# Layer norm, gated decaying scan and mixture-of-experts over four token batches

A Trainium2 kernel in Tile, and a series of changes to it. Each change is traced through the code, then its result is given.

For each batch of 1024 tokens `batch_row` traces four `states` and four `queries` products and then four `gates` products on the tensor engine; each multiplies a weight tile of tag `"w"` with the batch's seven blocks of tag `"quarter"` (after batch 0 the part with `B21` is done by `inner_steps` at even `m`, for two products at once), and its last step is traced inside the next product through `left`. Meanwhile `prep` normalises the next batch into the DRAM tile `rows`, `load_turned` reads it back transposed, and batches after the first reload weight sums from `wsum` and, into `inside` of the one-slot tag `"x2"`, from `wsum2`. Conflicting accesses to one tile keep their traced order, other ready work may be reordered, and a load given to `tc.keep_in_program_order` stays behind the `nc.sync` DMA traced last before it. The Trainium skill's page "SBUF — State Buffer" gives about 208 KiB usable per partition; the tiles that live together in the other pools take at least 134 KiB (five of 12 KiB in `three`, two `"w"` tiles of 14, six lines of 4, and 22 in `one`, `scratch` and `small`), which leaves room for nine quarter blocks of 8 KiB: seven of one batch and two of the next.

## The inputs

The reference program's inputs, by name, type and shape:

~~~text
L0_attn_x: float32 [4, 1024, 1024]
L0_attn_Wq: float32 [1024, 1024]
L0_attn_Wv: float32 [1024, 1024]
L0_attn_Wg: float32 [1024, 1024]
L0_attn_Wo: float32 [1024, 1024]
L0_attn_beta: float32 [16]
L0_attn_ln_g: float32 [1024]
L0_attn_ln_b: float32 [1024]
L0_ffn_router_w: float32 [64, 1024]
L0_ffn_w1: float32 [64, 384, 1024]
L0_ffn_v1: float32 [64, 384, 1024]
L0_ffn_w2: float32 [64, 384, 1024]
~~~

## The kernel

This version passes the check below. Parts that the changes do not touch are left out, as marked.

~~~python
from itertools import islice
from contextlib import ExitStack, contextmanager
import concourse.bass as bass
import concourse.tile as tile
from concourse import mybir
from concourse._compat import with_exitstack
from concourse.masks import make_identity
F32 = mybir.dt.float32
I32 = mybir.dt.int32
AF = mybir.ActivationFunctionType
ALU = mybir.AluOpType
AX = mybir.AxisListType
PSUM = bass.MemoryType.PSUM
DRAM = bass.MemoryType.DRAM
P = 128
B, S, D = 4, 1024, 1024
NTOK = B * S
KD = D // P
KH = KD // 2
SH = S // 2
NM = SH // P
E, K, F, C = 64, 8, 384, 128
KF = F // P
TH = P // 2
Q = 32
NQ = P // Q
DQ = D // NQ
NROW = NTOK + C
EPS = 1e-5
WARM = 4
EXP_MIN = -87.3
TAKEN = -1.0e30
NSLOT = 7
NIN = 5
KQ, SQ = KH // 2, SH // 2
NWT = 4
BLOCKS = ((0, 0), (1, 0), (1, 1), (0, 1))
H0, H1 = slice(0, SH), slice(SH, S)
ORDERED = [mybir.EngineType.PE, mybir.EngineType.DVE, mybir.EngineType.Activation]
def left_sums(eng, t, pin=lambda ins: None):
    pin(eng.tensor_tensor(t[:, 4], t[:, 3], t[:, 2], ALU.add))
    eng.tensor_tensor(t[:, 5], t[:, 4], t[:, 0], ALU.subtract)
    eng.tensor_tensor(t[:, 3], t[:, 0], t[:, 3], ALU.subtract)
    eng.tensor_tensor(t[:, 6], t[:, 1], t[:, 5], ALU.subtract)
def right_sums(eng, blocks, new, keep=False):
    t3 = blocks["T3"] = new("T3")
    eng.tensor_tensor(t3, blocks["B22"], blocks["B12"], ALU.subtract)
    yield
    b12 = blocks["B12"] if keep else blocks.pop("B12")
    t1 = blocks["T1"] = new("T1") if keep else b12
    eng.tensor_tensor(t1, b12, blocks["B11"], ALU.subtract)
    yield
    t2 = blocks["T2"] = new("T2")
    eng.tensor_tensor(t2, blocks["B22"], t1, ALU.subtract)
    yield
    t4 = blocks["T4"] = new("T4")
    eng.tensor_tensor(t4, blocks["B21"], t2, ALU.subtract)
    yield
def load_block(nc, to, w, i, c0, n):
    nc.sync.dma_start(
        out=to, in_=w[i * SH : (i + 1) * SH, c0 : c0 + n].rearrange("(k p) n -> p k n", p=P)
    )
@contextmanager
def in_order(tc, engines=None):
    traced = tc.nc.cur_bb.bb.instructions
    begin = len(traced)
    yield
    last = {}
    for ins in list(traced[begin:]):
        if engines is not None and ins.engine not in engines:
            continue
        if ins.engine in last:
            tc.add_manual_dep(
                ins,
                last[ins.engine].name,
                mybir.DependencyInfo(mybir.DependencyClass.NoSync, mybir.DependencyReason.DATA),
                reason="in order",
            )
        last[ins.engine] = ins
class Pools:
    def __init__(self, ctx, tc):
        def pool(name, bufs, space=None):
            kw = {} if space is None else {"space": space}
            return ctx.enter_context(tc.tile_pool(name=name, bufs=bufs, **kw))
        self.one = pool("one", 1)
# ... lines 86 to 89 left out
        self.scratch = pool("scratch", 2)
        self.small = pool("small", 2)
        self.ps2 = pool("ps2", 2, PSUM)
        self.ps1 = pool("ps1", 1, PSUM)
    def x(self, name, second=False):
        return self.three.tile([P, 3, S], F32, tag="x2" if second else "x", bufs=1, name=name)
    def y(self, name):
        return self.three.tile([P, 3, S], F32, tag="y", name=name)
    def block(self, name):
        return self.quarter.tile([P, KH, SH], F32, tag="quarter", name=name)
    def bank(self, tag, shape, name):
        return (self.ps1 if tag in "tr" else self.ps2).tile(shape, F32, tag=tag, name=name)
def inner_steps(nc, pools, lhs, more, blocks, top, bottom, name):
    lefts = [lhs[:, 1, 0:KQ], lhs[:, 1, KQ:KH]] + [more[:, i] for i in range(NIN)]
    def acc(ps, slot, right, start=False):
        for k in range(KQ):
            nc.tensor.matmul(
                ps,
                lhsT=lefts[slot][:, k, :],
                rhs=blocks[right][:, k, :],
                start=start and k == 0,
                stop=k == KQ - 1,
                skip_group_check=True,
            )
    def add(to, ps):
        nc.vector.tensor_tensor(to, to, ps, ALU.add)
    q0, q1 = slice(0, SQ), slice(SQ, SH)
    a, c, b = (
# ... lines 118 to 137 left out
def steps(nc, pools, lhs, blocks, c11, c12, c22, then, name, begun=None, inner=None):
    def acc(ps, slot, right, start, stop):
        for k in range(KH):
            nc.tensor.matmul(
                ps,
                lhsT=lhs[:, slot, k, :],
                rhs=blocks[right][:, k, :],
                start=start and k == 0,
                stop=stop and k == KH - 1,
                skip_group_check=True,
            )
    def copied(ps, part):
        t = pools.scratch.tile([P, SH], F32, tag="sc", name=f"sc{part}_{name}")
        nc.scalar.copy(t, ps)
        return t
    a, b = begun if begun else (pools.bank("a", [P, SH], f"pa_{name}"), None)
    if not begun:
        acc(a, 0, "B11", True, True)
    s1 = copied(a, 1)
    yield
    if inner is not None:
        inner = iter(inner)
        next(inner, None)
    elif not begun:
        b = pools.bank("b", [P, SH], f"pb_{name}")
        acc(b, 1, "B21", True, True)
# ... lines 164 to 183 left out
    acc(a, 2, "T4", False, True)
    then(a)
def product(
    nc, pools, lhs, blocks, c11, c12, c22, then, before, name, late=None, begun=None, inner=None
):
    todo = steps(nc, pools, lhs, blocks, c11, c12, c22, then, name, begun, inner)
    next(todo)
    next(todo)
    if before is not None:
        before()
    for _ in range(3):
        next(todo)
    if late is not None:
        late()
    next(todo)
    return lambda: next(todo, None)
# ... lines 200 to 216 left out
):
    nc = tc.nc
    dram = ctx.enter_context(tc.tile_pool(name="dram", bufs=1, space=DRAM))
    rows = dram.tile([NROW, D], F32, name="rows")
    wtab = dram.tile([NROW, E], F32, name="wtab")
    gated = dram.tile([B, NM, P, 4, KH, P], F32, name="gated")
    wsum = dram.tile([3, NM, P, NSLOT, KH, P], F32, name="wsum")
    wsum2 = dram.tile([3, NM // 2, P, NIN, KQ, P], F32, name="wsum2")
    pools = Pools(ctx, tc)
    ident = pools.one.tile([P, P], F32, name="ident")
# ... lines 227 to 236 left out
):
    nc = tc.nc
    one, line, small = pools.one, pools.line, pools.small
    zero = line.tile([P, S], F32, tag="line", name="zero")
    nc.vector.memset(zero, 0.0)
    warm = pools.bank("c", [P, SH], "warm")
    def warmed():
        return nc.tensor.matmul(warm, lhsT=ident, rhs=zero[:, H0], start=True, stop=True)
    for _ in range(WARM):
        warmed()
    lam = one.tile([P, KD], F32, name="lam")
    nc.scalar.dma_start(out=lam, in_=beta)
    g_sb = one.tile([P, KD], F32, name="g_sb")
    nc.scalar.dma_start(out=g_sb, in_=ln_g)
    b_sb = one.tile([P, KD], F32, name="b_sb")
    nc.scalar.dma_start(out=b_sb, in_=ln_b)
    r_sb = one.tile([P, KD, E], F32, tag="tables", name="r_sb")
    eps = one.tile([P, 1], F32, name="eps")
    nc.gpsimd.memset(eps, EPS)
    root = one.tile([P, 1], F32, name="root")
    nc.scalar.activation(root, eps, AF.Sqrt)
    mean_w = one.tile([P, TH], F32, name="mean_w")
    nc.gpsimd.memset(mean_w, 1.0 / D)
    fold = one.tile([P, E], F32, name="fold")
    nc.vector.tensor_tensor(fold, ident[:, 0:E], ident[:, E : 2 * E], ALU.add)
    best = one.tile([E, C], F32, name="best")
# ... lines 263 to 268 left out
    def moments(t, mv, name):
        st = small.tile([P, 2, 6], F32, tag="st", name=f"st_{name}")
        for i in range(2):
            nc.vector.bn_stats(st[:, i, :], t[:, i * 512 : (i + 1) * 512])
        nc.vector.bn_aggr(mv, st)
    def normed(t, mv, rs, to=None):
        nc.vector.tensor_scalar(
            t if to is None else to, t, mv[:, 0:1], rs, ALU.subtract, ALU.mult
        )
    def by_quarter(t, order):
        return t.rearrange(f"p ({order} j) -> p q k j", q=NQ, k=KD)
    def turned(t, blocks, h, n, name, banks="tt"):
        for i in range(2):
            pt = pools.bank(banks[i], [P, KH, P], f"pt_{name}_{i}")
            for k in range(KH):
                c = i * KH + k
                nc.tensor.transpose(pt[:, k, :], t[:, c * P : (c + 1) * P], ident)
            nc.scalar.copy(blocks[f"B{i + 1}{h + 1}"][:, :, n * P : (n + 1) * P], pt)
    def prep_first():
        blocks = quarters[0] = {}
        for h in range(2):
            for i in range(2):
                blocks[f"B{i + 1}{h + 1}"] = pools.block(f"xT_0_{h}_{i}")
        groups = [pools.y(f"x_0_{g}") if g > 1 else pools.x(f"x_0_{g}", g == 1) for g in range(NM)]
        tiles = [xs[:, j, :] for xs in groups for j in range(2)]
        ws = [
            pools.left.tile([P, NSLOT, KH, P], F32, tag="w", name=f"w_0_{w}_0") for w in range(2)
        ]
        mv = one.tile([P, 2 * NM, 2], F32, name="mv_0")
        rs = one.tile([P, 2 * NM], F32, name="rs_0")
        tables = [mv[:, n, :] for n in range(2 * NM)]
        roots = [rs[:, n : n + 1] for n in range(2 * NM)]
        def load_x(n):
            nc.sync.dma_start(out=tiles[n], in_=x[n * P : (n + 1) * P, :])
        def load_w(w, slots):
            for slot in slots:
                i, o = BLOCKS[slot]
                load_block(nc, ws[w][:, slot], wvqg[w], i, o * SH, P)
        def root_of(n):
            nc.scalar.activation(roots[n], tables[n][:, 1:2], AF.Sqrt, bias=eps)
        def norm(n):
            nc.vector.reciprocal(roots[n], roots[n])
            normed(tiles[n], tables[n], roots[n])
        def turn(n):
            turned(tiles[n], blocks, n // NM, n % NM, f"0_{n}", "tr")
        def begin(w, half, slot):
# ... lines 315 to 318 left out
            for k in range(KH):
                nc.tensor.matmul(
                    banks[w, slot][:, cols],
                    lhsT=ws[w][:, slot, k, :],
                    rhs=blocks[("B11", "B21")[slot]][:, k, cols],
                    start=(half == 0 and k == 0),
                    stop=(k == KH - 1),
                    skip_group_check=True,
                )
        banks = {}
        then = {
            0: [warmed],
            1: [warmed, lambda: begin(0, 0, 0)],
            2: [lambda: begin(0, 0, 1)],
            3: [lambda: begin(1, 0, 0)],
            4: [lambda: begin(1, 0, 1)],
            5: [lambda: begin(0, 1, 0)],
            7: [lambda: begin(0, 1, 1), lambda: begin(1, 1, 0), lambda: begin(1, 1, 1)],
        }
        with in_order(tc):
# ... lines 339 to 345 left out
            load_x(7)
            nc.sync.dma_start(out=r_sb, in_=router)
            for w in range(2):
                load_w(w, (2, 3))
            for n in range(2):
                moments(tiles[n], tables[n], f"{n}")
                root_of(n)
                norm(n)
            for n in range(2 * NM):
                turn(n)
                if n + 2 < 2 * NM:
                    moments(tiles[n + 2], tables[n + 2], f"{n + 2}")
                    root_of(n + 2)
                if 0 < n and n + 1 < 2 * NM:
                    norm(n + 1)
                for work in then.get(n, ()):
                    work()
            nc.scalar.activation(lam, lam, AF.Sigmoid)
            left_sums(nc.vector, ws[0])
            sums(0)
            left_sums(nc.vector, ws[1])
            logits[0] = scored(0)
        logits[0] = by_token(0, logits[0])
        begun.update({w: (banks[w, 0], banks[w, 1]) for w in range(2)})
        for g, xs in enumerate(groups):
            later.append((2 * g * P, xs))
        for w in range(2):
            nc.gpsimd.dma_start(out=wsum[w, 0], in_=ws[w])
        return ws
    def prep(b, h):
        for g in range(NM // 2):
            xs = pools.x(f"x_{b}_{h}_{g}")
            mv = small.tile([P, 2, 2], F32, tag="mv", name=f"mv_{b}_{h}_{g}")
            r0 = b * S + h * SH + 2 * g * P
            for j in range(2):
                loaded = nc.sync.dma_start(
                    out=xs[:, j, :], in_=x[r0 + j * P : r0 + (j + 1) * P, :]
                )
                tc.keep_in_program_order(loaded)
                moments(xs[:, j, :], mv[:, j, :], f"{b}_{h}_{g}_{j}")
            rs = small.tile([P, 2], F32, tag="rs", name=f"rs_{b}_{h}_{g}")
            nc.scalar.activation(rs, mv[:, :, 1], AF.Sqrt, bias=eps)
            nc.vector.reciprocal(rs, rs)
            for j in range(2):
                to = xs[:, (2, 0)[j], :]
                normed(
                    by_quarter(xs[:, j, :], "k q"), mv[:, j, :], rs[:, j : j + 1],
                    by_quarter(to, "q k"),
                )
                nc.gpsimd.dma_start(out=rows[r0 + j * P : r0 + (j + 1) * P, :], in_=to)
    def load_turned(b, h):
        blocks = quarters.setdefault(b, {})
        for i in range(2):
            blocks[f"B{i + 1}{h + 1}"] = pools.block(f"xT_{b}_{h}_{i}")
        for g in range(NM // 2):
            xs = pools.x(f"xq_{b}_{h}_{g}")
            for j in range(2):
                n = 2 * g + j
                r0 = b * S + h * SH + n * P
                for q in range(NQ):
                    loaded = nc.sync.dma_start(
                        out=xs[q * Q : (q + 1) * Q, j, :].rearrange("i (r c) -> i r c", r=NQ),
                        in_=rows[r0 : r0 + P, q * DQ : (q + 1) * DQ].rearrange(
                            "(r i) c -> i r c", i=Q
                        ),
                    )
                    tc.keep_in_program_order(loaded)
                for i in range(2):
                    nc.vector.transpose(
                        blocks[f"B{i + 1}{h + 1}"][:, :, n * P : (n + 1) * P].rearrange(
                            "p k (r i) -> p k r i", i=Q
                        ),
                        xs[:, j, :].rearrange("p (r k j) -> p k r j", r=NQ, j=Q)[
                            :, i * KH : (i + 1) * KH
                        ],
                    )
    def store(r0, xs):
        for j in range(2):
            to = xs[:, (2, 0)[j], :]
            copied = nc.scalar.copy(by_quarter(to, "q k"), by_quarter(xs[:, j, :], "k q"))
            tc.keep_in_program_order(copied)
            nc.gpsimd.dma_start(out=rows[r0 + j * P : r0 + (j + 1) * P, :], in_=to)
    def scored(b):
        blocks = quarters[b]
        two = pools.bank("r", [P, SH], f"lg2_{b}")
        for k in reversed(range(KD)):
            for h in (1, 0):
                nc.tensor.matmul(
                    two[h * E : (h + 1) * E, :],
                    lhsT=r_sb[:, k, :],
                    rhs=blocks[f"B{k // KH + 1}{h + 1}"][:, k % KH, :],
                    start=(k == KD - 1),
                    stop=(k == 0),
                    tile_position=(0, h * E),
                )
        both = line.tile([P, SH], F32, tag="line", name=f"lgs_{b}")
        nc.scalar.copy(both, two)
        return both
    def by_token(b, both):
        lg = pools.bank("r", [P, NM, 2 * E], f"lg_{b}")
        for j in range(NM):
            nc.tensor.transpose(lg[:, j, :], both[:, j * P : (j + 1) * P], ident)
        return lg
    def route(b, lg):
# ... lines 450 to 452 left out
        mx = small.tile([P, n], F32, tag="mx", name=f"mx_{b}")
        nc.vector.tensor_reduce(mx, lg, AX.X, ALU.max)
        sh = line.tile(wide, F32, tag="line", name=f"sh_{b}")
        nc.vector.tensor_tensor(sh, lg, mx.unsqueeze(2).to_broadcast(wide), ALU.subtract)
        nc.vector.tensor_scalar(sh, sh, EXP_MIN, None, ALU.max)
        sel = small.tile(wide, F32, tag="sel", bufs=1, name=f"sel_{b}")
        for j in range(n):
            top = small.tile([P, K], F32, tag="top", name=f"top_{b}_{j}")
# ... lines 461 to 465 left out
        sm = small.tile([P, n], F32, tag="mx", name=f"sm_{b}")
        nc.vector.tensor_reduce(sm, sh, AX.X, ALU.add)
        nc.vector.reciprocal(sm, sm)
        nc.vector.tensor_tensor(sh, sh, sm.unsqueeze(2).to_broadcast(wide), ALU.mult)
        for h in range(2):
            r0 = b * S + h * SH
            nc.gpsimd.dma_start(
                out=wtab[r0 : r0 + SH, :].rearrange("(j p) e -> p j e", p=P),
                in_=sh.rearrange("p (j h) e -> p j h e", h=2)[:, :, h, :],
            )
        sels[b] = sel.rearrange("p (j h) e -> p j h e", h=2)
    def take(b):
        cur = one.tile([E, C + S], F32, tag="cur", name=f"cur_{b}")
        sT = pools.bank("r", [P, SH], f"sT_{b}")
        for j in range(NM):
            done = nc.tensor.transpose(
                sT[:, j * P : (j + 1) * P], sels[b][:, j].rearrange("p h e -> p (h e)"), ident
            )
            if j == 0:
                tc.keep_in_program_order(done)
        key = line.tile([P, SH], I32, tag="line", name=f"key_{b}")
        for h in range(2):
            part = slice(h * E, (h + 1) * E)
            nc.gpsimd.iota(key[part], pattern=[[-B, SH]], base=-B * h * SH, channel_multiplier=0)
            nc.vector.scalar_tensor_tensor(
                cur[:, C + h * SH : C + (h + 1) * SH],
                key[part],
                float(NTOK - b),
                sT[part],
                ALU.add,
                ALU.mult,
            )
        nc.vector.tensor_copy(cur[:, 0:C], best)
        for r in range(C // 8):
            eight = best[:, r * 8 : r * 8 + 8]
            nc.vector.max(eight, cur)
            if r < C // 8 - 1:
                nc.vector.match_replace(cur, eight, cur, 0.0)
            if r % 2 == 1:
                yield
    def sums(b):
        for _ in right_sums(
            nc.vector,
            quarters[b],
            lambda n: pools.block(f"x{n}_{b}"),
            keep=b == 0,
        ):
            pass
        if b > 0:
            (t,) = inside
            b21 = quarters[b]["B21"]
            blocks = {
                f"B{i + 1}{j + 1}": b21[:, i * KQ : (i + 1) * KQ, j * SQ : (j + 1) * SQ]
                for i in range(2)
                for j in range(2)
            }
            free = [
                t[:, (NIN + 2 * i) * KQ * P : (NIN + 2 * i + 2) * KQ * P].rearrange(
                    "p (k n) -> p k n", k=KQ
                )
                for i in range(3)
            ]
            for _ in right_sums(nc.vector, blocks, lambda n: free.pop()):
                pass
            quarters[b]["inner"] = blocks
    inside = []
    def inner_lefts():
        (t,) = inside
        return t[:, 0 : NIN * KQ * P].rearrange("p (s k i) -> p s k i", s=NIN, k=KQ)
    def inner_weights(w, pair):
        if not inside:
            inside.append(pools.x("inside", True).rearrange("p a b -> p (a b)"))
        (t,) = inside
        n = KH * 2 * P
        a = t[:, 0:n].rearrange("p (k n) -> p k n", k=KH)
        to = t[:, n : 2 * n].rearrange("p (s k i) -> p s k i", s=4, k=KQ)
        i, o = BLOCKS[1]
        load_block(nc, a, wvqg[w], i, o * SH + 2 * pair * P, 2 * P)
        a11, a12, a21, a22 = (
            a[:, k : k + KQ, c : c + P] for c in (0, P) for k in (0, KQ)
        )
        s3, s1, s2, s4 = (to[:, j] for j in range(4))
        add = nc.gpsimd.tensor_tensor
        add(s1, a21, a22, ALU.add)
        add(s2, s1, a11, ALU.subtract)
        add(s3, a11, a21, ALU.subtract)
        add(s4, a12, s2, ALU.subtract)
        nc.gpsimd.dma_start(out=wsum2[w, pair, :, 0], in_=a22)
        nc.gpsimd.dma_start(out=wsum2[w, pair, :, 1:], in_=to)
    def weights(b, w, m):
        if b == 0 and m == 0 and w in begun:
            return first[w]
        t = pools.left.tile([P, NSLOT, KH, P], F32, tag="w", name=f"w_{b}_{w}_{m}")
        if b == 0:
            for slot, (i, o) in enumerate(BLOCKS):
                load_block(nc, t[:, slot], wvqg[w], i, o * SH + m * P, P)
            left_sums(nc.gpsimd, t)
            nc.gpsimd.dma_start(out=wsum[w, m], in_=t)
        else:
            nc.sync.dma_start(out=t, in_=wsum[w, m])
            if m % 2 == 0:
                nc.sync.dma_start(out=inner_lefts(), in_=wsum2[w, m // 2])
        return t
    def scan(to, of, c, initial):
        decay = lam[:, c : c + 1].to_broadcast([P, to.shape[-1]])
        nc.vector.tensor_tensor_scan(to, decay, of, initial, ALU.mult, ALU.add)
    first = prep_first()
    def batch_row(b, left):
        place = {c: i for i, c in enumerate((0, 4, 1, 5, 2, 6, 3, 7))}
        ys = [pools.y(f"y_{b}_{i}") for i in range(3)]
        def y(c, cols=slice(0, S)):
            return ys[place[c] // 3][:, place[c] % 3, cols]
        mean = ys[2][:, 2, :]
        sum1 = one.tile([P, S], F32, tag="sum1", name=f"sum1_{b}")
        sum2 = one.tile([P, S], F32, tag="sum2", name=f"sum2_{b}")
# ... lines 581 to 583 left out
        def line_of(name, m):
            if (name, m) in kept:
                return kept.pop((name, m))
            return line.tile([P, S], F32, tag="line", name=f"{name}_{b}_{m}")
        def inner(m, lhs, top, name, bottom):
            if b == 0:
                return None
            if m % 2 == 1:
                return ()
            return inner_steps(
                nc, pools, lhs, inner_lefts(), quarters[b]["inner"], top, bottom(), f"{name}_{b}_{m}"
            )
        def ahead(name, m):
            t = kept[name, m + 1] = line_of(name, m + 1)
            return t[:, H0]
        def collect_waiting():
            while waiting:
                waiting.pop(0)()
        def all_channels(t, name):
# ... lines 603 to 612 left out
            return [
                (slice(i * TH, (i + 1) * TH), (H0, H1)[h], ps[h * TH : (h + 1) * TH])
                for h in range(2)
                for i in range(2)
            ]
        def states(m, left):
            lo = line_of("lo", m)
            hi = line.tile([P, S], F32, tag="line", name=f"hi_{b}_{m}")
            def then(c21):
                scan(lo, lo, m, 0.0)
                scan(hi[:, H0], c21, m + KH, 0.0)
                scan(hi[:, H1], hi[:, H1], m + KH, hi[:, SH - 1 : SH])
            w = weights(b, 0, m)
            left = product(
                nc, pools, w, quarters[b],
                lo[:, H0], lo[:, H1], hi[:, H1], then, left, f"v_{b}_{m}", collect_waiting,
                begun.get(0) if b == 0 and m == 0 else None,
                inner(m, w, lo[:, H0], "v", lambda: ahead("lo", m)),
            )
            return lo, hi, left
        def queries(m, lo, hi, left):
            def collect(c):
                add = (nc.vector if m == NM - 1 else nc.gpsimd).tensor_tensor
                add(sum1, y(0) if c == KH else sum1, y(c), ALU.add)
                away = line.tile([P, S], F32, tag="line", name=f"away_{b}_{c}")
                nc.vector.tensor_tensor(away, y(c), y(0), ALU.subtract)
                done = nc.scalar.activation(sum2 if c == KH else away, away, AF.Square)
                if m < NM - 1:
                    tc.keep_in_program_order(done)
                if c != KH:
                    add(sum2, sum2, away, ALU.add)
            def then(c21):
                nc.vector.tensor_tensor(y(m + KH, H0), c21, hi[:, H0], ALU.mult)
                nc.vector.tensor_tensor(y(m), y(m), lo, ALU.mult)
                nc.vector.tensor_tensor(y(m + KH, H1), y(m + KH, H1), hi[:, H1], ALU.mult)
                for c in (m, m + KH):
                    if c > 0:
                        waiting.append(lambda c=c: collect(c))
                if m == NM - 1:
                    collect_waiting()
            w = weights(b, 1, m)
            left = product(
                nc, pools, w, quarters[b],
                y(m, H0), y(m, H1), y(m + KH, H1), then, left, f"q_{b}_{m}", None,
                begun.get(1) if b == 0 and m == 0 else None,
                inner(m, w, y(m, H0), "q", lambda: y(m + 1, H0)),
            )
            return left
        def find_spread():
            off = line.tile([P, S], F32, tag="line", name=f"off_{b}")
            nc.vector.scalar_tensor_tensor(off, y(0), -float(KD), sum1, ALU.mult, ALU.add)
            for rows, cols, ps in all_channels(sum1, f"mean_{b}"):
                nc.scalar.copy(mean[rows, cols], ps)
            nc.vector.tensor_tensor(y(0), y(0), mean, ALU.subtract)
            nc.vector.scalar_tensor_tensor(off, y(0), 0.5 * KD, off, ALU.mult, ALU.add)
            nc.vector.tensor_tensor(off, off, y(0), ALU.mult)
            nc.vector.scalar_tensor_tensor(sum2, off, 2.0, sum2, ALU.mult, ALU.add)
            rstd = one.tile([P, S], F32, tag="sum1", name=f"rstd_{b}")
            for rows, cols, ps in all_channels(sum2, f"var_{b}"):
                nc.scalar.activation(rstd[rows, cols], ps, AF.Sqrt, bias=eps[rows])
            nc.vector.reciprocal(rstd, rstd)
            spread.append(rstd)
        def gates(m, w, left):
            lo = line_of("glo", m)
            hi = line.tile([P, S], F32, tag="line", name=f"ghi_{b}_{m}")
            def then(c21):
                (rstd,) = spread
                nc.scalar.activation(hi[:, H0], c21, AF.Silu)
                nc.scalar.activation(lo, lo, AF.Silu)
                nc.scalar.activation(hi[:, H1], hi[:, H1], AF.Silu)
                for i, (c, gate) in enumerate(((m, lo), (m + KH, hi))):
                    yc = y(c)
                    if c > 0:
                        nc.vector.tensor_tensor(yc, yc, mean, ALU.subtract)
                    nc.vector.scalar_tensor_tensor(
                        yc, yc, g_sb[:, c : c + 1], rstd, ALU.mult, ALU.mult
                    )
                    nc.vector.scalar_tensor_tensor(
                        yc, yc, b_sb[:, c : c + 1], gate, ALU.add, ALU.mult
                    )
                    for h in range(2):
                        slot = (0, 1)[i] if h == 0 else (3, 2)[i]
                        nc.gpsimd.dma_start(
                            out=gated[b, :, :, slot, m, :].rearrange("u p j -> p u j"),
                            in_=yc[:, h * SH : (h + 1) * SH].rearrange("p (u j) -> p u j", u=NM),
                        )
            return product(
                nc, pools, w, quarters[b],
                lo[:, H0], lo[:, H1], hi[:, H1], then, left, f"g_{b}_{m}",
                find_spread if m == 0 else None, None,
                inner(m, w, lo[:, H0], "g", lambda: ahead("glo", m)),
            )
        taking = take(b)
        for m in range(NM):
            lo, hi, left = states(m, left)
            if m == 0:
                route(b, logits[b])
            if b == 0 and m == 0:
                for tokens in later:
                    store(*tokens)
                for to in (rows[NTOK:NROW, :], wtab[NTOK:NROW, :], out[NTOK:NROW, :]):
                    tc.keep_in_program_order(
                        nc.gpsimd.dma_start(out=to, in_=zero[:, 0 : to.shape[1]])
                    )
            for _ in range((0, 2, 1, 1)[m]):
                next(taking)
            left = queries(m, lo, hi, left)
            next(taking)
            if b + 1 < B:
                if m == 1:
                    prep(b + 1, 0)
                elif m == 2:
                    load_turned(b + 1, 0)
            if m == NM - 1:
                tc.keep_in_program_order(
                    nc.sync.dma_start(
                        out=out[b * S : (b + 1) * S, :], in_=x[b * S : (b + 1) * S, :]
                    )
                )
        if b == B - 1:
            routed(*chosen())
        for m in range(NM):
            if m == 0 and b + 1 < B:
                prep(b + 1, 1)
            if m == NM - 1 and b + 1 < B:
                load_turned(b + 1, 1)
                logits[b + 1] = by_token(b + 1, scored(b + 1))
                sums(b + 1)
            w = weights(b, 2, m)
            if b == 0 and m < NM - 1:
                for pair in range(NM // 2):
                    inner_weights(m, pair)
            if m == NM - 1 and b == B - 1:
                turn_first()
            left = gates(m, w, left)
        return left
    def chosen():
        def numbers(name, op, value):
            t = small.tile([P, 1], I32, tag="n", name=f"{name}_i")
            nc.gpsimd.iota(t, pattern=[[0, 1]], base=0, channel_multiplier=1)
            if op is not None:
                nc.vector.tensor_scalar(t, t, value, None, op)
            f = one.tile([P, 1], F32, name=name)
            nc.vector.tensor_copy(f, t)
            return f
        def found(n, keys, spare, name):
            i = line.tile([P, 3, n], I32, tag="line", name=f"int_{name}")
            f = line.tile([P, 2, n], F32, tag="line", name=f"float_{name}")
            nc.vector.tensor_scalar(i[:, 0], keys, -1.0, float(NTOK), ALU.mult, ALU.add)
            nc.vector.tensor_scalar(
                i[:, 1], i[:, 0], B - 1, 10, ALU.bitwise_and, ALU.logical_shift_left
            )
            nc.vector.tensor_scalar(i[:, 2], i[:, 0], 2, None, ALU.logical_shift_right)
            nc.vector.tensor_tensor(f[:, 0], i[:, 1], i[:, 2], ALU.add)
            spare(f[:, 1], keys)
            nc.vector.tensor_tensor(f[:, 0], f[:, 0], f[:, 1], ALU.add)
            return f[:, 0]
        kT = pools.bank("r", [P, E], "kT")
        nc.tensor.transpose(kT, best, ident[0:E, 0:E])
        slot = numbers("slot", None, 0)
        nc.vector.tensor_scalar(slot, slot, float(NTOK - NTOK // B), None, ALU.add)
        def spare(empty, keys):
            nc.vector.tensor_scalar(empty, keys, 0.0, slot, ALU.is_equal, ALU.mult)
        tables = one.tile([P, 1 + NQ, E], I32, tag="tables", name="tables")
        idx, part = tables[:, 0, :], tables[:, 1:, :]
        r_s = found(E, kT, spare, "s")
        nc.vector.tensor_copy(idx, r_s)
        wide = line.tile([E, NQ, NQ, Q], F32, tag="line", name="wide")
        nc.vector.tensor_copy(
            wide,
            best.rearrange("e (r i) -> e r i", i=Q).unsqueeze(2).to_broadcast([E, NQ, NQ, Q]),
        )
        kq = pools.bank("t", [P, NQ, E], "kq")
        for r in range(NQ):
            nc.tensor.transpose(
                kq[:, r, :], wide[:, r].rearrange("e q i -> e (q i)"), ident[0:E, 0:E]
            )
        inner = numbers("inner", ALU.bitwise_and, Q - 1)
        nc.vector.tensor_scalar(inner, inner, float(NTOK - NTOK // B), None, ALU.add)
        def spare_part(empty, keys):
            for r in range(NQ):
                to = small.tile([P, 1], F32, tag="mx", name=f"inner_{r}")
                nc.vector.tensor_scalar(to, inner, float(r * Q), None, ALU.add)
                cols = slice(r * E, (r + 1) * E)
                nc.vector.tensor_scalar(
                    empty[:, cols], keys[:, cols], 0.0, to, ALU.is_equal, ALU.mult
                )
        r_q = found(NQ * E, kq.rearrange("p r e -> p (r e)"), spare_part, "q")
        quad = numbers("quad", ALU.logical_shift_right, 5)
        nc.vector.tensor_scalar(
            part.rearrange("p r e -> p (r e)"), r_q, float(NQ), quad, ALU.mult, ALU.add
        )
        return idx, part
# ... lines 806 to 809 left out
class Experts:
    def __init__(self, tc, pools, ident, rows, wtab, gated, wo, w1, v1, w2, out):
        self.tc, self.nc, self.pools, self.ident = tc, tc.nc, pools, ident
        self.rows, self.wtab, self.gated = rows, wtab, gated
        self.wo, self.ws, self.out = wo, ((w1, KD), (v1, KD), (w2, KF)), out
        self.weights, self.xTs, self.wo_b, self.slots, self.xg = {}, {}, {}, {}, None
    def load(self, e, n):
        if e >= E:
            return
        pools, (w, k) = self.pools, self.ws[n]
        pair, second = max(e - 2, 0) // 2, e % 2
        if n == 1 or n == 0 and not second:
            slot = n, second
        elif n == 0:
            slot = pair % 2
        else:
            slot = 1 if e < 2 else (pair + 1 - second) % 2
        if slot not in self.slots:
            name = f"w{n}_{e}"
            t = pools.x(name, n == 0) if e == 0 and n < 2 else pools.y(name)
            self.slots[slot] = t.rearrange("p a b -> p (a b)")
        t = self.slots[slot]
        self.weights[e, n] = t.rearrange("p (k f) -> p k f", k=k)
        done = self.nc.sync.dma_start(out=t, in_=w[e])
        if (e, n) == (1, 1):
            self.tc.keep_in_program_order(done)
    def gather(self, e):
        if e >= E:
# ... lines 838 to 841 left out
        for r in range(NQ):
            nc.gpsimd.indirect_dma_start(
                out=self.xg[:, e % 2 * NQ + r, :],
                out_offset=None,
                in_=self.rows.rearrange("n (q c) -> (n q) c", q=NQ),
                in_offset=bass.IndirectOffsetOnAxis(ap=self.part[:, r, e : e + 1], axis=0),
            )
        if e < NWT:
            self.gather_wt(e)
    def gather_wt(self, e):
        if e < E:
            self.nc.gpsimd.indirect_dma_start(
                out=self.wt[:, e % NWT, :],
                out_offset=None,
                in_=self.wtab,
                in_offset=bass.IndirectOffsetOnAxis(ap=self.idx[:, e : e + 1], axis=0),
            )
    def places(self):
        pools = self.pools
        t = pools.left.tile([P, NSLOT, KH, P], F32, tag="w", name="t23")
# ... lines 862 to 868 left out
        self.s = {0: pools.one.tile([P, 4, KH, TH], F32, tag="cur", name="s")}
    def more_places(self):
        pools = self.pools
        t = pools.line.tile([P, S], F32, tag="line", name="s1")
        self.s[1] = t.rearrange("p (i k c) -> p i k c", i=4, k=KH)
        self.ys = [pools.line.tile([P, D], F32, tag="line", name=f"ys{i}") for i in range(2)]
        t = pools.small.tile([P, 2 * NM, E], F32, tag="sel", bufs=1, name="up")
        self.up = t.rearrange("p a b -> p (a b)")[:, 0:F]
    def turned(self, e):
        if e >= E:
            return
        if e < 2:
            self.xTs[e] = self.pools.line.tile([P, KD, P], F32, tag="line", name=f"xgT_{e}")
# ... lines 882 to 888 left out
    def left_sums(self, e):
        if e >= E:
            return
        vector = self.nc.vector
        a11, a12, a21, a22 = self.left_blocks(e)
        s1, s2, s3, s4 = (self.s[e % 2][:, i] for i in range(4))
        vector.tensor_tensor(s3, a11, a21, ALU.subtract)
        vector.tensor_tensor(s1, a21, a22, ALU.add)
        vector.tensor_tensor(s2, s1, a11, ALU.subtract)
        vector.tensor_tensor(s4, a12, s2, ALU.subtract)
    def left_blocks(self, e):
        xT = self.xTs[e % 2]
        return [xT[:, k : k + KH, i : i + TH] for i in (TH, 0) for k in (0, KH)]
    def right_blocks(self, e):
        return [self.weights[e, n][:, k : k + KH] for n in range(2) for k in (0, KH)]
# ... lines 904 to 933 left out
        def turn_on(n):
            for _ in islice(turning or (), n):
                pass
# ... lines 937 to 969 left out
    def split_hidden(self, e, second):
        self.split = self.p6 if second else self.s[0].rearrange("p i k c -> p (i k c)")[:, 0:F]
        self.nc.vector.transpose(
            self.split.rearrange("p (x i) -> p x i", i=Q),
            self.acts[e % 2].rearrange("p (x j) -> p x j", j=Q),
        )
    def turn_hidden(self, e):
        split = self.split.rearrange("p (j q i) -> p j q i", q=NQ, i=Q)
        for r in range(NQ):
            for q in range(NQ):
                self.nc.scalar.copy(
                    self.hT(e)[q * Q : (q + 1) * Q, :, r * Q : (r + 1) * Q],
                    split[r * Q : (r + 1) * Q, :, q, :],
                )
                yield
    def turn_alone(self, e):
        pt = self.banks["D"][:, 0:F].rearrange("p (j i) -> p j i", i=P)
        for j in range(KF):
            self.nc.tensor.transpose(pt[:, j, :], self.acts[e % 2][:, j * P : (j + 1) * P], self.ident)
        self.nc.scalar.copy(self.hT(e), pt)
    def hT(self, e):
        return self.acts[e % 2].rearrange("p (j i) -> p j i", i=P)
# ... lines 992 to 1009 left out
    def load_wo(self):
        for name, (i, o) in zip(("B11", "B21", "B22", "B12"), BLOCKS):
            self.wo_b[name] = self.pools.block(f"wo_{name}")
            load_block(self.nc, self.wo_b[name], self.wo, i, o * SH, SH)
    def load_gated(self, u):
        t = self.pools.left.tile([P, NSLOT, KH, P], F32, tag="w", name=f"gated_{u}")
        self.nc.sync.dma_start(out=t[:, 0:4], in_=self.gated[u // NM, u % NM])
        return t
    def project(self, u, t):
# ... lines 1019 to 1021 left out
        lo = pools.one.tile([P, D], F32, tag="sum1", name=f"olo_{u}")
        hi = pools.one.tile([P, D], F32, tag="sum2", name=f"ohi_{u}")
        def to(h):
            r0 = b * S + h * SH + m * P
            return self.out[r0 : r0 + P]
        def add(o, h):
            nc.gpsimd.dma_start(out=to(h), in_=o, accum_op=ALU.add)
        last = u == B * NM - 1
        there = self.xTs[0].rearrange("p k i -> p (k i)")
        def join(cols, o):
            nc.vector.tensor_tensor(there[:, cols], there[:, cols], o, ALU.add)
        def then(c21):
            if last:
                join(H0, c21)
                nc.sync.dma_start(out=to(1), in_=there)
            else:
                nc.scalar.copy(hi[:, H0], c21)
                add(hi, 1)
# ... lines 1040 to 1049 left out
    def begin(self, idx, part):
        self.idx, self.part = idx, part
        v = self.pools.line.tile([P, S], F32, tag="line", name="act")
        self.acts = [v[:, 0:F], v[:, F : 2 * F]]
        self.wt = v[:, 2 * F :].rearrange("p (x e) -> p x e", e=E)
        for n in (1, 0):
            self.load(0, n)
        self.gather(0)
    def turn_first(self):
        self.places()
        self.turned(0)
        self.left_sums(0)
        for n in (3, 1):
            self.right_sum(0, n)
# ... lines 1064 to 1079 left out
        def project(n):
            nonlocal todo, u, left, gated
            for _ in range(n):
                if left == 0:
                    todo, left = self.project(u, gated), NSLOT
                next(todo, None)
                left -= 1
                if left == 0:
                    u += 1
                    gated = self.load_gated(u) if u < units else None
# ... lines 1090 to 1141 left out
def kernel(**inputs):
# ... lines 1143 to 1146 left out
    def channels(v):
        return v.reshape(KD, P).T
    def up(w):
        return w.reshape(E, F, KD, P).transpose(0, 3, 2, 1).reshape(E, P, KD * F)
# ... lines 1151 to 1167 left out
    for name, v in given.items():
        v = np.ascontiguousarray(v)
        arrays[f"in_{name}_dram"] = v
        args.append(
            nc.dram_tensor(
# ... lines 1173 to 1175 left out
    args.append(nc.dram_tensor("out_0_dram", (NROW, D), F32, kind="ExternalOutput").ap())
# ... lines 1177 to 1181 left out
~~~

## The check

Each version is built for the chip and then run in the instruction-level simulator with its race detector on. The run must end, and the outputs must be finite and agree with the reference within bounds. A version can fail by a data race (a PSUM bank conflict among them), a semaphore race, a deadlock, NaN or inf, wrong values, a read of memory that it has not written, or a refusal by the build. The simulator fills memory that was never written with NaN and refuses most reads of bytes that still belong to an earlier tile. Tile gives a tile its slot at its first write; tiles of one tag take their slots in the order in which the code first writes them, while other ready work may be reordered; a deadlock over slots is found when the kernel is built.

## Change 1, to the kernel above

~~~diff
--- before.py
+++ after.py
@@ -562,7 +562,9 @@
             left_sums(nc.gpsimd, t)
             nc.gpsimd.dma_start(out=wsum[w, m], in_=t)
         else:
-            nc.sync.dma_start(out=t, in_=wsum[w, m])
+            loaded = nc.sync.dma_start(out=t, in_=wsum[w, m])
+            if b < B - 1 or w < 2:
+                tc.keep_in_program_order(loaded)
             if m % 2 == 0:
                 nc.sync.dma_start(out=inner_lefts(), in_=wsum2[w, m // 2])
         return t
~~~

The change pins the `wsum[w, m]` load in `weights` with `tc.keep_in_program_order` for later batches, except `w == 2` of the last one. Two things are to be checked: whether every "w" slot awaited by a pinned load is freed without work traced after it, and whether the loads of `load_turned(b + 1, 1)` can finish without the `gates` product whose pinned weight load follows them.

`prep_first` holds two tiles of tag `"w"` at once, so a pinned `wsum[w, m]` load waits at most for the tile two calls back. Its last matmuls run through `before()` in the product between, traced earlier, so these slots come free.

Batch 0 takes the unpinned `load_block` path. Batch 1, at `m == NM - 1`, still holds `B11`, `T1` in `B12`'s place, `B22`, `T2`, `T3` and `T4` for its last gate product; `B21` is free, because `inner` is `()` for odd `m`. With `xT_2_0_0`, `xT_2_0_1` and `xT_2_1_0` that is 6 + 3 = 9 quarter blocks, all that fit, so `xT_2_1_1` waits.

Its transposes read `xq_2_1_0`, which therefore keeps the one `"x"` slot, and the pinned loads of `xq_2_1_1` wait for it. The `wsum[2, 3]` load is pinned behind them, and `gates` needs that tile before it can release any of the six blocks. Block waits for product, product for weights, weights for `xq_2_1_1`, and that for the block: a deadlock.

Verdict: it deadlocks.

Result: the version deadlocked.

~~~text
DeadlockException: Deadlock detected!
Tile w0_0_3987 (needed by I-3988, InstDMACopy from kernel.py::835) is waiting for a slot of tag 'x2' of pool 'three' (bufs=1); all of that tag's slots are held by inside_1010.
Tile xq_2_1_1_2284 (needed by I-2285, InstDMACopy from kernel.py::406) is waiting for a slot of tag 'x' of pool 'three' (bufs=1); all of that tag's slots are held by xq_2_1_0_2271.
Tile xT_2_1_1_2270 (needed by I-2277, InstStreamTranspose from kernel.py::414) is waiting for a slot of tag 'quarter' of pool 'quarter' (bufs=9); all of that tag's slots are held by xT2_1_1314, xT3_1_1311, xT4_1_1316, xT_1_0_0_808, xT_1_1_0_1259, xT_1_1_1_1260, xT_2_0_0_1876, xT_2_0_1_1877, xT_2_1_0_2269.
If the tiles on a line above must be live at the same time, raise bufs= for their tag or give some of them another tag.
[cut]
~~~

## Change 2, to the kernel above

~~~diff
--- before.py
+++ after.py
@@ -57,7 +57,7 @@
     eng.tensor_tensor(t4, blocks["B21"], t2, ALU.subtract)
     yield
 def load_block(nc, to, w, i, c0, n):
-    nc.sync.dma_start(
+    return nc.sync.dma_start(
         out=to, in_=w[i * SH : (i + 1) * SH, c0 : c0 + n].rearrange("(k p) n -> p k n", p=P)
     )
 @contextmanager
@@ -372,27 +372,26 @@
         for w in range(2):
             nc.gpsimd.dma_start(out=wsum[w, 0], in_=ws[w])
         return ws
-    def prep(b, h):
-        for g in range(NM // 2):
-            xs = pools.x(f"x_{b}_{h}_{g}")
-            mv = small.tile([P, 2, 2], F32, tag="mv", name=f"mv_{b}_{h}_{g}")
-            r0 = b * S + h * SH + 2 * g * P
-            for j in range(2):
-                loaded = nc.sync.dma_start(
-                    out=xs[:, j, :], in_=x[r0 + j * P : r0 + (j + 1) * P, :]
-                )
-                tc.keep_in_program_order(loaded)
-                moments(xs[:, j, :], mv[:, j, :], f"{b}_{h}_{g}_{j}")
-            rs = small.tile([P, 2], F32, tag="rs", name=f"rs_{b}_{h}_{g}")
-            nc.scalar.activation(rs, mv[:, :, 1], AF.Sqrt, bias=eps)
-            nc.vector.reciprocal(rs, rs)
-            for j in range(2):
-                to = xs[:, (2, 0)[j], :]
-                normed(
-                    by_quarter(xs[:, j, :], "k q"), mv[:, j, :], rs[:, j : j + 1],
-                    by_quarter(to, "q k"),
-                )
-                nc.gpsimd.dma_start(out=rows[r0 + j * P : r0 + (j + 1) * P, :], in_=to)
+    def prep(b, h, g):
+        if b == B:
+            return
+        xs = pools.x(f"x_{b}_{h}_{g}")
+        mv = small.tile([P, 2, 2], F32, tag="mv", name=f"mv_{b}_{h}_{g}")
+        r0 = b * S + h * SH + 2 * g * P
+        for j in range(2):
+            loaded = nc.sync.dma_start(out=xs[:, j, :], in_=x[r0 + j * P : r0 + (j + 1) * P, :])
+            tc.keep_in_program_order(loaded)
+            moments(xs[:, j, :], mv[:, j, :], f"{b}_{h}_{g}_{j}")
+        rs = small.tile([P, 2], F32, tag="rs", name=f"rs_{b}_{h}_{g}")
+        nc.scalar.activation(rs, mv[:, :, 1], AF.Sqrt, bias=eps)
+        nc.vector.reciprocal(rs, rs)
+        for j in range(2):
+            to = xs[:, (2, 0)[j], :]
+            normed(
+                by_quarter(xs[:, j, :], "k q"), mv[:, j, :], rs[:, j : j + 1],
+                by_quarter(to, "q k"),
+            )
+            nc.gpsimd.dma_start(out=rows[r0 + j * P : r0 + (j + 1) * P, :], in_=to)
     def load_turned(b, h):
         blocks = quarters.setdefault(b, {})
         for i in range(2):
@@ -540,7 +539,7 @@
         a = t[:, 0:n].rearrange("p (k n) -> p k n", k=KH)
         to = t[:, n : 2 * n].rearrange("p (s k i) -> p s k i", s=4, k=KQ)
         i, o = BLOCKS[1]
-        load_block(nc, a, wvqg[w], i, o * SH + 2 * pair * P, 2 * P)
+        tc.keep_in_program_order(load_block(nc, a, wvqg[w], i, o * SH + 2 * pair * P, 2 * P))
         a11, a12, a21, a22 = (
             a[:, k : k + KQ, c : c + P] for c in (0, P) for k in (0, KQ)
         )
@@ -562,9 +561,10 @@
             left_sums(nc.gpsimd, t)
             nc.gpsimd.dma_start(out=wsum[w, m], in_=t)
         else:
-            nc.sync.dma_start(out=t, in_=wsum[w, m])
+            pin = tc.keep_in_program_order if b < B - 1 or w < 2 else lambda ins: None
+            pin(nc.sync.dma_start(out=t, in_=wsum[w, m]))
             if m % 2 == 0:
-                nc.sync.dma_start(out=inner_lefts(), in_=wsum2[w, m // 2])
+                pin(nc.sync.dma_start(out=inner_lefts(), in_=wsum2[w, m // 2]))
         return t
     def scan(to, of, c, initial):
         decay = lam[:, c : c + 1].to_broadcast([P, to.shape[-1]])
@@ -653,7 +653,8 @@
             w = weights(b, 1, m)
             left = product(
                 nc, pools, w, quarters[b],
-                y(m, H0), y(m, H1), y(m + KH, H1), then, left, f"q_{b}_{m}", None,
+                y(m, H0), y(m, H1), y(m + KH, H1), then, left, f"q_{b}_{m}",
+                (lambda: prep(b + 1, 0, m)) if m < 2 else None,
                 begun.get(1) if b == 0 and m == 0 else None,
                 inner(m, w, y(m, H0), "q", lambda: y(m + 1, H0)),
             )
@@ -696,10 +697,14 @@
                             out=gated[b, :, :, slot, m, :].rearrange("u p j -> p u j"),
                             in_=yc[:, h * SH : (h + 1) * SH].rearrange("p (u j) -> p u j", u=NM),
                         )
+            def late():
+                if m == 0:
+                    find_spread()
+                prep(b + 1, 1, m)
             return product(
                 nc, pools, w, quarters[b],
                 lo[:, H0], lo[:, H1], hi[:, H1], then, left, f"g_{b}_{m}",
-                find_spread if m == 0 else None, None,
+                late if m < 2 else None, None,
                 inner(m, w, lo[:, H0], "g", lambda: ahead("glo", m)),
             )
         taking = take(b)
@@ -719,9 +724,7 @@
             left = queries(m, lo, hi, left)
             next(taking)
             if b + 1 < B:
-                if m == 1:
-                    prep(b + 1, 0)
-                elif m == 2:
+                if m == 2:
                     load_turned(b + 1, 0)
             if m == NM - 1:
                 tc.keep_in_program_order(
@@ -732,13 +735,11 @@
         if b == B - 1:
             routed(*chosen())
         for m in range(NM):
-            if m == 0 and b + 1 < B:
-                prep(b + 1, 1)
+            w = weights(b, 2, m)
             if m == NM - 1 and b + 1 < B:
                 load_turned(b + 1, 1)
                 logits[b + 1] = by_token(b + 1, scored(b + 1))
                 sums(b + 1)
-            w = weights(b, 2, m)
             if b == 0 and m < NM - 1:
                 for pair in range(NM // 2):
                     inner_weights(m, pair)
~~~

The change splits `prep` by group into the `late` hooks of `queries` and `gates`, pins the `inner_weights` and most `weights` loads, and moves `weights(b, 2, m)` above `load_turned`. Two things are to be checked: whether each pinned load waits only for slots and readers that need no later pinned load, and whether `prep` has written every `rows` range before `load_turned` reads it.

The pinned `load_block` in `inner_weights` waits for the previous pair's four adds and its `wsum2` store of `a22`, the first one for the `"x2"` slot of `x_0_1`, `inner_lefts()` for the previous even product or batch 0's `wsum2` stores, and `prep` for the one `"x"` slot, all traced earlier. A `"w"` slot, of the two or more that `ws` needs, returns when the tile two calls back is read. `load_turned(b + 1, 0)` puts two blocks beside the batch's seven, nine in all.

`load_turned(b + 1, 1)` does wait for blocks that the last `gates` product frees, but `w = weights(b, 2, m)` precedes it, and the next pinned load, in `weights(b + 1, 0, 0)`, is traced after that product. The last batch leaves `w == 2` unpinned, so its gate loads need not follow `Experts` loads that wait for `inside`.

`prep(b + 1, 0, m)` runs in `queries` at 0 and 1, before `load_turned` at `m == 2`; `late` runs `prep(b + 1, 1, m)` at 0 and 1, before 3. Each call stores 2 × 128 rows, so two cover a half's 512, and the reads depend on those stores.

Verdict: it passes the check.

Result: the version passed the check.

## Change 3, on top of change 2

~~~diff
--- before.py
+++ after.py
@@ -561,10 +561,9 @@
             left_sums(nc.gpsimd, t)
             nc.gpsimd.dma_start(out=wsum[w, m], in_=t)
         else:
-            pin = tc.keep_in_program_order if b < B - 1 or w < 2 else lambda ins: None
-            pin(nc.sync.dma_start(out=t, in_=wsum[w, m]))
+            nc.sync.dma_start(out=t, in_=wsum[w, m])
             if m % 2 == 0:
-                pin(nc.sync.dma_start(out=inner_lefts(), in_=wsum2[w, m // 2]))
+                nc.sync.dma_start(out=inner_lefts(), in_=wsum2[w, m // 2])
         return t
     def scan(to, of, c, initial):
         decay = lam[:, c : c + 1].to_broadcast([P, to.shape[-1]])
@@ -735,11 +734,11 @@
         if b == B - 1:
             routed(*chosen())
         for m in range(NM):
-            w = weights(b, 2, m)
             if m == NM - 1 and b + 1 < B:
                 load_turned(b + 1, 1)
                 logits[b + 1] = by_token(b + 1, scored(b + 1))
                 sums(b + 1)
+            w = weights(b, 2, m)
             if b == 0 and m < NM - 1:
                 for pair in range(NM // 2):
                     inner_weights(m, pair)
~~~

The change removes the pins from both `weights` loads of later batches and moves `weights(b, 2, m)` back below the `load_turned` block. Two things are to be checked: whether the unpinned `wsum` and `inner_lefts()` loads can always be placed so that the pinned `prep` and `load_turned` loads make progress, and whether the pinned `inner_weights` loads wait only for readers traced before them.

Without a pin the `wsum[w, m]` load waits for a `"w"` slot, returned by the tile two calls back, and for batch 0's `wsum` store, and `inner_lefts()` for the previous even product's reads of `inside` or batch 0's `wsum2` stores; all are traced earlier. At `m == NM - 1` the call stands below `load_turned(b + 1, 1)`, whose second block must wait: six blocks kept for the last gate product and three of the next batch fill nine slots (in batch 0, which still needs `B21`, seven and two, so both blocks wait). The weight load is ready meanwhile and may pass the waiting pinned loads, so `gates` runs, `B11` (in batch 0 also `B21`) is released, the transposes follow, and the `"x"` slot moves on. Where a pinned `prep` load stays behind a weight load traced before it, that load needs nothing later.

`inner_weights` runs for `b == 0` and `m < NM - 1`, twice each, so six pinned loads write columns 0 to 1023 of `inside`. The first needs the `"x2"` slot of `x_0_1`, which `store` has already sent to `rows`. Each later one waits for the previous pair's four gpsimd adds and its `wsum2` store of `a22`, traced before it.

Verdict: it passes the check.

Result: the version passed the check.

## Change 4, on top of change 3

~~~diff
--- before.py
+++ after.py
@@ -561,7 +561,9 @@
             left_sums(nc.gpsimd, t)
             nc.gpsimd.dma_start(out=wsum[w, m], in_=t)
         else:
-            nc.sync.dma_start(out=t, in_=wsum[w, m])
+            loaded = nc.sync.dma_start(out=t, in_=wsum[w, m])
+            if b < B - 1 or w < 2:
+                tc.keep_in_program_order(loaded)
             if m % 2 == 0:
                 nc.sync.dma_start(out=inner_lefts(), in_=wsum2[w, m // 2])
         return t
@@ -734,11 +736,11 @@
         if b == B - 1:
             routed(*chosen())
         for m in range(NM):
+            w = weights(b, 2, m)
             if m == NM - 1 and b + 1 < B:
                 load_turned(b + 1, 1)
                 logits[b + 1] = by_token(b + 1, scored(b + 1))
                 sums(b + 1)
-            w = weights(b, 2, m)
             if b == 0 and m < NM - 1:
                 for pair in range(NM // 2):
                     inner_weights(m, pair)
~~~

The change pins the `wsum[w, m]` load alone, except for `w == 2` of the last batch, and calls `weights(b, 2, m)` before the `load_turned` block. Two things are to be checked: whether the unpinned `inner_lefts()` load can be issued whenever a pinned load depends on its product, and whether the pinned load at `m == NM - 1` gets its "w" slot without `load_turned` finishing.

For even `m` and `b > 0`, `weights` issues `inner_lefts()` unpinned into columns 0 to 1279 of `inside`. It waits for the previous even product's inner matmuls, or batch 0's `wsum2` stores, all traced earlier. Nothing keeps it behind a pinned load, so when a pinned `wsum` load waits for a `"w"` slot that its product frees, it can go out. The last batch leaves `w == 2` unpinned too, so its gate loads may pass the `Experts` load that waits for `inside`.

At `m == NM - 1`, `weights(b, 2, m)` is traced before `load_turned(b + 1, 1)`. `ws` needs at least two `"w"` slots, so the load waits at most for the tile of `m == 1`, whose last step ran through `before()` in the product for `m == 2`. The tile arrives, the last gate product reads `B11` and releases it, and the second block of `load_turned` gets a slot. The next pinned load after `load_turned`, in `weights(b + 1, 0, 0)`, is traced after that product, so no circle forms.

Verdict: it passes the check.

Result: the version passed the check.

## Change 5, on top of change 3

~~~diff
--- before.py
+++ after.py
@@ -561,7 +561,9 @@
             left_sums(nc.gpsimd, t)
             nc.gpsimd.dma_start(out=wsum[w, m], in_=t)
         else:
-            nc.sync.dma_start(out=t, in_=wsum[w, m])
+            loaded = nc.sync.dma_start(out=t, in_=wsum[w, m])
+            if b < B - 1 or w < 2:
+                tc.keep_in_program_order(loaded)
             if m % 2 == 0:
                 nc.sync.dma_start(out=inner_lefts(), in_=wsum2[w, m // 2])
         return t
@@ -703,7 +705,7 @@
             return product(
                 nc, pools, w, quarters[b],
                 lo[:, H0], lo[:, H1], hi[:, H1], then, left, f"g_{b}_{m}",
-                late if m < 2 else None, None,
+                find_spread if m == 0 else None, None,
                 inner(m, w, lo[:, H0], "g", lambda: ahead("glo", m)),
             )
         taking = take(b)
@@ -734,11 +736,11 @@
         if b == B - 1:
             routed(*chosen())
         for m in range(NM):
+            w = weights(b, 2, m)
             if m == NM - 1 and b + 1 < B:
                 load_turned(b + 1, 1)
                 logits[b + 1] = by_token(b + 1, scored(b + 1))
                 sums(b + 1)
-            w = weights(b, 2, m)
             if b == 0 and m < NM - 1:
                 for pair in range(NM // 2):
                     inner_weights(m, pair)
~~~

The change pins most `wsum[w, m]` loads, moves `weights(b, 2, m)` above the `load_turned` block, and passes `find_spread` instead of `late` to the `gates` product. Two things are to be checked: whether each pinned `weights` load gets its "w" slot without work traced after it, and whether both halves of each later batch's `rows` are written before `load_turned` reads them.

At `m == NM - 1`, `weights(b, 2, m)` is traced before `load_turned(b + 1, 1)`. `ws` needs two `"w"` slots at least, so its pinned load waits at most for the tile of `m == 1`, whose final matmuls ran through `before()` in the product for `m == 2`. The last batch exempts `w == 2`. Every pinned weight load gets its slot.

In the version it starts from, `prep(b + 1, 1, m)` is called only inside `late`. That function is still defined, but `product` now receives `find_spread if m == 0 else None`, so nothing calls `late`. `queries` still runs `prep(b + 1, 0, m)` for the first halves, and `store` writes batch 0. Rows 1536 to 2047, 2560 to 3071 and 3584 to 4095 of `rows` have no writer.

At `b == 0`, `m == 3`, `load_turned(1, 1)` forms `r0` = 1024 + 512 + 0 = 1536 and reads a 128 × 256 part of `rows` from there. No store precedes it for those bytes, so the simulator delivers NaN in every element.

Verdict: it produces NaN or inf.

Result: the version produced NaN or inf.

~~~text
NonfiniteError: rows_57 has 32768 nan elements, 100%
~~~

## Change 6, on top of change 2

~~~diff
--- before.py
+++ after.py
@@ -539,7 +539,7 @@
         a = t[:, 0:n].rearrange("p (k n) -> p k n", k=KH)
         to = t[:, n : 2 * n].rearrange("p (s k i) -> p s k i", s=4, k=KQ)
         i, o = BLOCKS[1]
-        tc.keep_in_program_order(load_block(nc, a, wvqg[w], i, o * SH + 2 * pair * P, 2 * P))
+        load_block(nc, a, wvqg[w], i, o * SH + 2 * pair * P, 2 * P)
         a11, a12, a21, a22 = (
             a[:, k : k + KQ, c : c + P] for c in (0, P) for k in (0, KQ)
         )
~~~

The change drops `tc.keep_in_program_order` from the `load_block` call in `inner_weights`, leaving the other pins. Two things are to be checked: whether the unpinned load into `inside` is still ordered after the earlier pair's adds and `wsum2` stores, and whether the remaining pinned loads can all proceed wherever the scheduler places that load.

`inner_weights` loads `a`, columns 0 to 1023 of `inside`, and writes `to`, columns 1024 to 2047. The four gpsimd adds read `a`, and one `wsum2` store reads `a22`, the other `to`. The next pair's load overwrites `a`, so it depends on those adds and that store through the accesses to the tile; its own adds depend on the load and, for `to`, on the other store. Dropping the pin removes only its place among `nc.sync` loads, so no pair is overtaken.

The load needs the `"x2"` slot of `x_0_1`, which `store` has sent to `rows`, and then only gpsimd work traced before it. Pinned loads traced later, such as `prep(1, 1, m)`, can follow it, and none traced earlier uses its data. At `m == NM - 1` `weights(b, 2, m)` precedes `load_turned(b + 1, 1)`, so the last gate product has its tile and frees the quarter blocks that `load_turned` awaits. `w == 2` of the last batch is unpinned and may pass `Experts` loads that wait for `inside`.

Verdict: it passes the check.

Result: the version passed the check.

## Change 7, on top of change 3

~~~diff
--- before.py
+++ after.py
@@ -539,7 +539,7 @@
         a = t[:, 0:n].rearrange("p (k n) -> p k n", k=KH)
         to = t[:, n : 2 * n].rearrange("p (s k i) -> p s k i", s=4, k=KQ)
         i, o = BLOCKS[1]
-        tc.keep_in_program_order(load_block(nc, a, wvqg[w], i, o * SH + 2 * pair * P, 2 * P))
+        load_block(nc, a, wvqg[w], i, o * SH + 2 * pair * P, 2 * P)
         a11, a12, a21, a22 = (
             a[:, k : k + KQ, c : c + P] for c in (0, P) for k in (0, KQ)
         )
@@ -561,7 +561,9 @@
             left_sums(nc.gpsimd, t)
             nc.gpsimd.dma_start(out=wsum[w, m], in_=t)
         else:
-            nc.sync.dma_start(out=t, in_=wsum[w, m])
+            loaded = nc.sync.dma_start(out=t, in_=wsum[w, m])
+            if b < B - 1 or w < 2:
+                tc.keep_in_program_order(loaded)
             if m % 2 == 0:
                 nc.sync.dma_start(out=inner_lefts(), in_=wsum2[w, m // 2])
         return t
@@ -734,11 +736,11 @@
         if b == B - 1:
             routed(*chosen())
         for m in range(NM):
+            w = weights(b, 2, m)
             if m == NM - 1 and b + 1 < B:
                 load_turned(b + 1, 1)
                 logits[b + 1] = by_token(b + 1, scored(b + 1))
                 sums(b + 1)
-            w = weights(b, 2, m)
             if b == 0 and m < NM - 1:
                 for pair in range(NM // 2):
                     inner_weights(m, pair)
~~~

The change unpins the `inner_weights` load, pins most `wsum[w, m]` loads but not the `inner_lefts()` load, and calls `weights(b, 2, m)` before the `load_turned` block. Two things are to be checked: whether the unpinned loads into `inside` can be issued wherever pinned loads depend on their products, and whether each pinned `wsum` load gets its "w" slot without later-traced work.

Two unpinned loads write `inside`: the `load_block` in `inner_weights`, for batch 0 and `m < NM - 1`, and `inner_lefts()` in later batches. The first fills columns 0 to 1023 and waits for the four gpsimd adds and the `wsum2` store of `a22` of the pair before. The second fills columns 0 to 1279 and waits for the previous even product's reads, or for batch 0's `wsum2` stores. All of this is traced earlier and neither load is held behind a pinned one, so the product that a pinned load's slot depends on gets its data.

`ws` needs at least two `"w"` slots, so a `wsum[w, m]` load waits at most for the tile two calls back, finished by a `before()` in the product between. At `m == NM - 1` the call precedes `load_turned(b + 1, 1)`: the last gate product can run, release `B11`, and give the second block of `load_turned` its slot. In the last batch `w == 2` is unpinned, so the gate loads may pass the `Experts` load that waits for `inside`.

Verdict: it passes the check.

Result: the version passed the check.

## Change 8, on top of change 3

~~~diff
--- before.py
+++ after.py
@@ -561,9 +561,11 @@
             left_sums(nc.gpsimd, t)
             nc.gpsimd.dma_start(out=wsum[w, m], in_=t)
         else:
-            nc.sync.dma_start(out=t, in_=wsum[w, m])
+            tc.keep_in_program_order(nc.sync.dma_start(out=t, in_=wsum[w, m]))
             if m % 2 == 0:
-                nc.sync.dma_start(out=inner_lefts(), in_=wsum2[w, m // 2])
+                tc.keep_in_program_order(
+                    nc.sync.dma_start(out=inner_lefts(), in_=wsum2[w, m // 2])
+                )
         return t
     def scan(to, of, c, initial):
         decay = lam[:, c : c + 1].to_broadcast([P, to.shape[-1]])
@@ -734,11 +736,11 @@
         if b == B - 1:
             routed(*chosen())
         for m in range(NM):
+            w = weights(b, 2, m)
             if m == NM - 1 and b + 1 < B:
                 load_turned(b + 1, 1)
                 logits[b + 1] = by_token(b + 1, scored(b + 1))
                 sums(b + 1)
-            w = weights(b, 2, m)
             if b == 0 and m < NM - 1:
                 for pair in range(NM // 2):
                     inner_weights(m, pair)
~~~

The change pins the `wsum` and `inner_lefts()` loads of every later batch, the last one's `w == 2` included, and moves `weights(b, 2, m)` above the `load_turned` block. Two things are to be checked: whether the last batch's pinned gate loads can issue without `Experts` loads that wait for `inside` to be released, and whether other pinned loads wait only for earlier-traced work.

In the last batch `routed(*chosen())` is traced before the gate loop and passes `idx, part`, the arguments of `Experts.begin`, which calls `self.load(0, n)` for `n` = 1 and 0. `load(0, 0)` takes `pools.x(name, n == 0)`, tag `"x2"` with `bufs=1`, and issues on `nc.sync`. Its only slot is held by `inside`, which the inner products of the gates for `m` = 0 and 2 still read through `inner_lefts()`.

The loads of `wsum[2, 0]` and `wsum2[2, 0]`, and those for later `m`, are traced after that load and pinned, so they stay behind it. The expert load waits for the release of `inside`, the release for the gate product of `m == 2`, that product for its pinned loads, and these for the expert load. One slot, one holder, and a closed circle: the build deadlocks.

The other pinned loads are clear. `weights(b, 2, m)` stands above `load_turned(b + 1, 1)`, so in earlier batches each pinned weight load waits for slots and readers of work traced before it.

Verdict: it deadlocks.

Result: the version deadlocked.

~~~text
DeadlockException: Deadlock detected!
Tile w0_0_3987 (needed by I-3988, InstDMACopy from kernel.py::835) is waiting for a slot of tag 'x2' of pool 'three' (bufs=1); all of that tag's slots are held by inside_972.
If the tiles on a line above must be live at the same time, raise bufs= for their tag or give some of them another tag.
  line 1179, in kernel: with tile.TileContext(nc) as tc:
~~~
